# A change to a kernel

A Trainium2 kernel in Tile. Each change is traced through the code before it is run; then its result is given, and at the end why.

## The inputs

From the reference program:

~~~python
kernel_name = 'mk_perceiver_d1_seqx_r2_412ca3'
~~~

The reference program's inputs, by name, type and shape:

~~~text
x: float32 [16, 64, 512]
ctx_1024: float32 [16, 512, 512]
mask_BxS2_bf1: bool [16, 512]
L0_xattn_g_x: float32 [512]
L0_xattn_b_x: float32 [512]
L0_xattn_g_l: float32 [512]
L0_xattn_b_l: float32 [512]
L0_xattn_w_q: float32 [512, 512]
L0_xattn_w_kv: float32 [512, 1024]
L0_xattn_w_out: float32 [512, 512]
L0_xattn_g_o: float32 [512]
L0_xattn_b_o: float32 [512]
L0_attn_Wq: float32 [512, 512]
L0_attn_Wk: float32 [512, 512]
L0_attn_Wv: float32 [512, 512]
L0_attn_Wo: float32 [512, 512]
L0_attn_lambda_q1: float32 [32]
L0_attn_lambda_k1: float32 [32]
L0_attn_lambda_q2: float32 [32]
L0_attn_lambda_k2: float32 [32]
L0_attn_ln_w: float32 [64]
L0_attn_ln_b: float32 [64]
L0_ffn_w_gate: float32 [1408, 512]
L0_ffn_w_up: float32 [1408, 512]
L0_ffn_w_down: float32 [512, 1408]
~~~

## The kernel

This version passes the check below. Parts that the changes do not touch are left out, as marked.

~~~python
# ... lines 1 to 5 stand in the diff
from concourse.masks import make_identity
from concourse._compat import with_exitstack
F32 = mybir.dt.float32
F32R = mybir.dt.float32r
U32 = mybir.dt.uint32
U8 = mybir.dt.uint8
AF = mybir.ActivationFunctionType
ALU = mybir.AluOpType
AX = mybir.AxisListType
PSUM = bass.MemoryType.PSUM
DRAM = bass.MemoryType.DRAM
P = 128
D = 512
KC = D // P
B = 16
S = 64
N = 512
NJ = N // P
NT = B * S // P
FF = 1408
NF = FF // P
BLK = 16
CHUNKS = [(at, min(D, FF - at)) for at in range(0, FF, D)]
MASKED = 3.0e38
BIG = 3.4e38
# ... lines 31 to 36 stand in the diff
def f32(t):
    return t.bitcast(F32)
class Common:
    def __init__(self, ctx, tc):
        nc = tc.nc
        self.tc, self.nc = tc, nc
        const = ctx.enter_context(tc.tile_pool(name="const", bufs=1))
        self.const = const
        self.ident = const.tile([P, P], F32, tag="ident", name="ident")
        make_identity(nc, self.ident)
        self.mhalf = const.tile([P, 8], F32, tag="mhalf", name="mhalf")
        nc.gpsimd.memset(self.mhalf, -0.5)
        self.mmagic = const.tile([P, 1], F32, tag="mmagic", name="mmagic")
        nc.gpsimd.memset(self.mmagic, -MAGIC)
        self.x_mv = const.tile([P, NT, 2], F32, tag="x_mv", name="x_mv")
        self.x = [const.tile([P, D], F32, tag=f"x{t}", name=f"x{t}") for t in range(NT)]
        self.small = ctx.enter_context(tc.tile_pool(name="small", bufs=4))
        self.slots = ctx.enter_context(tc.tile_pool(name="slots", bufs=1))
        self.ps_mm = ctx.enter_context(tc.tile_pool(name="ps_mm", bufs=3, space=PSUM))
# ... lines 56 to 61 stand in the diff
        return self.ps_mm.tile([P, D], F32, tag="mm", name=name)
    def tr(self, name):
        return self.ps_tr.tile([P, D], F32, tag="tr", name=name)
    def product(self, ps, parts, ks, start=True, stop=True):
        terms = [(0, 2), (0, 3), (1, 2)]
        n, last = 0, len(terms) * len(ks) - 1
        for i, j in terms:
            for k in ks:
                p = parts(k)
                self.nc.tensor.matmul(
                    ps, lhsT=p[i], rhs=p[j], start=start and n == 0, stop=stop and n == last
                )
                n += 1
    def split(self, hi, lo, src, by=None):
        self.nc.scalar.copy(hi, src)
        (by or self.nc.vector).tensor_tensor(lo, src, f32(hi), ALU.subtract)
    def halves(self, raw, hi, lo, src, by=None):
        self.nc.sync.dma_start(raw, src.rearrange("(k p) n -> p k n", p=P))
        for k in range(KC):
            self.split(hi[:, k, :], lo[:, k, :], raw[:, k, :], by)
        return hi, lo
    def rstd(self, var, n, eps, scale, name):
        nc = self.nc
        r = self.small.tile([P, n], F32, tag=f"rstd{n}", name=f"rstd_{name}")
        nc.gpsimd.tensor_scalar(r, var, scale, eps, ALU.mult, ALU.add)
        nc.gpsimd.tensor_tensor(r, r, self.mhalf[:, :n], ALU.pow)
        return r
    def moments(self, src, name, out=None):
        nc = self.nc
        st = self.small.tile([P, 6], F32, tag="st", name=f"st_{name}")
        mv = out if out is not None else self.small.tile([P, 2], F32, tag="mv", name=f"mv_{name}")
        nc.vector.bn_stats(st, src)
        nc.vector.bn_aggr(mv, st)
        r = mv[:, 1:2]
        nc.gpsimd.tensor_scalar(r, r, 1.0, LN_EPS, ALU.mult, ALU.add)
        self.last = nc.gpsimd.tensor_tensor(r, r, self.mhalf[:, :1], ALU.pow).ins
# ... lines 98 to 104 stand in the diff
                pt[:, c * P : (c + 1) * P], src[:, c * P : (c + 1) * P], self.ident
            )
    def fp4(self, pool, w, n, name, by=None, tag="q_e"):
        nc = self.nc
        by = by or nc.vector
        nb = n // BLK
        def blocks(t):
            return t.rearrange("p (n b) -> p n b", b=BLK)
        def spread(t):
            return t.unsqueeze(2).to_broadcast([P, nb, BLK])
        m = self.small.tile([P, nb], F32, tag="q_m", name=f"qm_{name}")
        s = self.small.tile([P, nb], F32, tag="q_s", name=f"qs_{name}")
        e = pool.tile([P, n], F32, tag=tag, name=f"qe_{name}")
        nc.vector.tensor_reduce(m, blocks(w), AX.X, ALU.max, apply_absolute_value=True)
        nc.vector.tensor_scalar(s, m, 1.0 / 6.0, 1e-12, ALU.mult, ALU.max)
        nc.vector.tensor_scalar(m, s, 1.0 + SHADE, None, ALU.mult)
        nc.vector.reciprocal(m, m)
        by.tensor_tensor(blocks(w), blocks(w), spread(m), ALU.mult)
        nc.vector.tensor_scalar(
            e.bitcast(U32), w.bitcast(U32), 0x7F800000, None, ALU.bitwise_and
        )
        nc.scalar.activation(e, e, AF.Relu, bias=self.mmagic, scale=MAGIC)
        nc.vector.scalar_tensor_tensor(w, e, MAGIC, w, ALU.add, ALU.add)
        nc.vector.scalar_tensor_tensor(w, w, MAGIC, e, ALU.subtract, ALU.subtract)
        by.tensor_tensor(blocks(w), blocks(w), spread(s), ALU.mult)
GB = 4
GT = GB // 2
class Scratch:
    def __init__(self, ctx, tc):
        pool = ctx.enter_context(tc.tile_pool(name="scratch", bufs=1, space=DRAM))
        def dram(name, shape):
            return pool.tile(shape, F32, tag=name, name=name)
        self.q = [dram(f"q_d{g}", [P, GB, KC, 2, S]) for g in range(B // GB)]
        self.k = [dram(f"k_d{g}", [P, GB, KC, 2, S]) for g in range(B // GB)]
        self.v = [dram(f"v_d{p}", [P, D]) for p in range(NT)]
        self.mr = [dram(f"mr_d{b}", [1, 2 * N]) for b in range(B)]
        self.gu = {
            (w, c): dram(f"{w}_d{c}", [P, 2, KC, n])
            for w in ("g", "u")
            for c, (_, n) in enumerate(CHUNKS)
        }
        self.dn = [dram(f"d_d{c}", [P, 2, n // P, D]) for c, (_, n) in enumerate(CHUNKS)]
class Quantise:
    def __init__(self, cm, sc, w1, w2, i):
        self.cm, self.sc, self.w1, self.w2 = cm, sc, w1, w2
        self.jobs = [(w, i["w_gate" if w == "g" else "w_up"], n, None) for n in range(NF) for w in "gu"]
        self.jobs += [("d", i["w_down"], r, c) for c in range(len(CHUNKS)) for r in range(KC)]
        self.jobs.reverse()
        self.ready = []
    def quantise(self, count=1):
        for _ in range(min(count, len(self.jobs))):
            job = which, src, r, c = self.jobs.pop()
            at, n = (0, D) if c is None else CHUNKS[c]
            w = self.w2.tile([P, D], F32, tag="tri", bufs=3, name=f"qw_{which}_{r}_{c}")[:, :n]
            self.cm.nc.sync.dma_start(w, src[r * P : (r + 1) * P, at : at + n])
            self.cm.fp4(self.w1, w, n, f"{which}_{r}_{c}")
            self.ready.append((job, w))
    def store(self, count=1):
        cm, nc = self.cm, self.cm.nc
        for _ in range(min(count, len(self.ready))):
            (which, _, r, c), w = self.ready.pop(0)
            nk = KC if c is None else CHUNKS[c][1] // P
            pt = cm.tr(f"qt_{which}_{r}_{c}")
            cm.transpose_chunks(pt, w, nk)
            hl = self.w1.tile([P, 2, KC, P], F32R, tag="q_hl", name=f"qhl_{which}_{r}_{c}")[:, :, :nk, :]
            cm.split(hl[:, 0], hl[:, 1], pt[:, : nk * P].rearrange("p (k n) -> p k n", n=P))
            if which == "d":
                dst = self.sc.dn[c][:, :, :, r * P : (r + 1) * P]
            else:
                cc, off = divmod(r, KC)
                dst = self.sc.gu[which, cc][:, :, :, off * P : (off + 1) * P]
            for h in range(2):
                nc.gpsimd.dma_start(dst[:, h], f32(hl[:, h]))
class Context:
    def __init__(self, cm, sc, i, gx, bx):
        self.cm, self.sc, self.i, self.gx, self.bx = cm, sc, i, gx, bx
        self.nat, self.mv, self.raw, self.mr, self.done = {}, {}, {}, {}, {}
    def load(self, b):
        if b < B:
            self.nat[b] = self.cm.slot(11, f"nat_{b}", F32)
            self.cm.nc.sync.dma_start(self.nat[b], self.i["ctx"][b].rearrange("(p j) d -> p j d", j=NJ))
            self.mv[b] = self.cm.small.tile([P, NJ, 2], F32, tag="cmv", name=f"cmv_{b}")
    def stats(self, b, j):
        if b < B:
            nc = self.cm.nc
            st = self.cm.small.tile([P, 6], F32, tag="st", name=f"cst_{b}_{j}")
            nc.vector.bn_stats(st, self.nat[b][:, j, :])
            nc.vector.bn_aggr(self.mv[b][:, j, :], st)
    def spread(self, b):
        if b >= B:
            return
        cm, nc, mv = self.cm, self.cm.nc, self.mv.pop(b)
        self.nat.pop(b)
        self.raw[b] = cm.slot(10, f"raw_{b}", F32)
        nc.sync.dma_start(self.raw[b], self.i["ctxT"][b].rearrange("(c p) n -> p c n", p=P))
        st = cm.small.tile([P, 2, NJ], F32, tag="mrs", name=f"mrs_{b}")
        nc.gpsimd.tensor_scalar(st[:, 1, :], mv[:, :, 1], 1.0, LN_EPS, ALU.mult, ALU.add)
        nc.gpsimd.tensor_tensor(st[:, 1, :], st[:, 1, :], cm.mhalf[:, :NJ], ALU.pow)
        nc.gpsimd.tensor_copy(st[:, 0, :], mv[:, :, 0])
        with nc.allow_non_contiguous_dma(reason="a few words for each partition"):
            nc.gpsimd.dma_start(self.sc.mr[b].rearrange("o (s p j) -> p (o s) j", s=2, j=NJ), st)
        self.mr[b] = cm.slots.tile([P, 2, N], F32, tag="mr", name=f"mr_{b}")
        nc.sync.dma_start(
            self.mr[b].rearrange("p s t -> p (s t)"), self.sc.mr[b].to_broadcast([P, 2 * N])
        )
    def chunk(self, b, c):
        if b >= B:
            return
        cm, nc = self.cm, self.cm.nc
        if c == 0:
            at = 6 + 2 * (b % 2)
            self.done[b] = cm.slot(at, f"xh_{b}"), cm.slot(at + 1, f"xl_{b}")
        hi, lo = (t[:, c, :] for t in self.done[b])
        t, mr = self.raw[b][:, c, :], self.mr[b]
        g, o = self.gx[:, c : c + 1], self.bx[:, c : c + 1]
        nc.gpsimd.tensor_tensor(t, t, mr[:, 0, :], ALU.subtract)
        nc.vector.scalar_tensor_tensor(t, t, g, mr[:, 1, :], ALU.mult, ALU.mult)
        nc.scalar.activation(hi, t, AF.Identity, bias=o)
        nc.vector.scalar_tensor_tensor(lo, t, o, f32(hi), ALU.add, ALU.subtract)
        if c == KC - 1:
            self.raw.pop(b), self.mr.pop(b)
class CrossWeights:
    def __init__(self, cm, i):
        self.cm, self.i = cm, i
# ... lines 229 to 231 left out
    def load(self, *names):
        nc = self.cm.nc
        with nc.allow_non_contiguous_dma(reason="a vector onto partitions"):
            for name in names:
                t = getattr(self, name.replace("_", ""))
                nc.sync.dma_start(t, self.i[name].rearrange("(c p) -> p c", p=P))
class SelfConstants:
    def __init__(self, cm, i):
        self.cm, self.i = cm, i
        nc, const = cm.nc, cm.const
        self.cos = const.tile([P, HEAD_DIM], F32, tag="cos", name="cos")
        self.sin = const.tile([P, HEAD_DIM], F32, tag="sin", name="sin")
        self.neglam = const.tile([P, 1], F32, tag="neglam", name="neglam")
        self.lnwb = const.tile([P, 2], F32, tag="lnwb", name="lnwb")
    def load(self):
        cm, nc, i = self.cm, self.cm.nc, self.i
        nc.sync.dma_start(self.cos, i["cos"])
        nc.sync.dma_start(self.sin, i["sin"])
        lv = cm.const.tile([P, 4, HEAD_DIM], F32, tag="lv", name="lv")
        for n, name in enumerate(("lq1", "lq2", "lk1", "lk2")):
            nc.sync.dma_start(lv[:, n, :], i[name].partition_broadcast(P))
        nc.vector.tensor_tensor(lv[:, :2, :], lv[:, :2, :], lv[:, 2:, :], ALU.mult)
        dots = cm.const.tile([P, 2], F32, tag="dots", name="dots")
        nc.vector.tensor_reduce(dots, lv[:, :2, :], AX.X, ALU.add)
        nc.scalar.activation(dots, dots, AF.Exp)
        nc.vector.tensor_tensor(self.neglam, dots[:, 1:2], dots[:, 0:1], ALU.subtract)
        nc.vector.tensor_scalar(self.neglam, self.neglam, -LAMBDA_INIT, None, ALU.add)
        with nc.allow_non_contiguous_dma(reason="a vector onto partitions"):
            for n, name in enumerate(("ln_w", "ln_b")):
                for h in range(2):
                    nc.sync.dma_start(
                        self.lnwb[h * S : (h + 1) * S, n : n + 1],
                        i[name].rearrange("(p o) -> p o", o=1),
                    )
        nc.vector.tensor_scalar_mul(self.lnwb, self.lnwb, 1.0 - LAMBDA_INIT)
def latents(tc, cm, sc, i, cw, cx, sa):
    with ExitStack() as ctx:
        _latents(ctx, tc, cm, sc, i, cw, cx, sa)
def _latents(ctx, tc, cm, sc, i, cw, cx, sa):
    nc = tc.nc
    pool = ctx.enter_context(tc.tile_pool(name="l_1", bufs=1, reuse_waits="tile"))
    for p in range(GT):
        nc.sync.dma_start(cm.x[p], i["x"][p * P : (p + 1) * P, :])
    def weight(name, hi, lo, src, by=None):
        for k in range(KC):
            raw = pool.tile([P, D], F32, tag="raw", bufs=6, name=f"raw_{name}_{k}")
            nc.sync.dma_start(raw, src[k * P : (k + 1) * P, :])
            cm.split(hi[:, k, :], lo[:, k, :], raw, by)
        return hi, lo
    wq_h = pool.tile([P, KC, D], F32R, tag="wqh", name="wqh")
    wq_l = pool.tile([P, KC, D], F32R, tag="wql", name="wql")
    w_k = cw.w_k = cm.slot(0, "wkh"), cm.slot(1, "wkl")
# ... lines 284 to 294 stand in the diff
            lns[g] = tuple(
                pool.tile([P, KC, GT * P], F32R, tag=f"ln{h}", bufs=2, name=f"ln{h}_{g}") for h in "hl"
            )
        pt = cm.tr(f"lt_{p}")
        cm.transpose_chunks(pt, zs.pop(p), KC)
# ... lines 300 to 309 stand in the diff
    def by_latent(ps):
        return ps.rearrange("p (b q) -> p b q", q=S)
    def queries(g):
        hi, lo = lns[g]
        st = pool.tile([P, GB, KC, 2, S], F32R, tag="qst", bufs=2, name=f"qst_{g}")
        for m in range(KC):
            cols = slice(m * P, (m + 1) * P)
            ps = cm.mm(f"lq_{g}_{m}")[:, : GT * P]
            cm.product(
                ps, lambda k: (wq_h[:, k, cols], wq_l[:, k, cols], hi[:, k, :], lo[:, k, :]), range(KC)
            )
            src = by_latent(ps)
            nc.scalar.mul(st[:, :, m, 0, :], src, S**-0.5)
            nc.vector.scalar_tensor_tensor(
                st[:, :, m, 1, :], src, S**-0.5, f32(st[:, :, m, 0, :]), ALU.mult, ALU.subtract
            )
        nc.gpsimd.dma_start(sc.q[g], f32(st))
    def keys(g):
        hi, lo = lns[g]
        st = pool.tile([P, GB, KC, 2, S], F32R, tag="kst", bufs=1, name=f"kst_{g}")
        for m in range(KC):
            cols = slice(m * P, (m + 1) * P)
            ps = cm.mm(f"lk_{g}_{m}")[:, : GT * P]
            cm.product(
                ps,
# ... lines 335 to 337 left out
            cm.split(st[:, :, m, 0, :], st[:, :, m, 1, :], by_latent(ps))
        nc.gpsimd.dma_start(sc.k[g], f32(st))
    def values(g):
        hi, lo = lns[g]
        for n in range(GT):
            p = g * GT + n
            rows = slice(n * P, (n + 1) * P)
            ps = cm.mm(f"lv_{p}")
            cm.product(
                ps,
                lambda k: (hi[:, k, rows], lo[:, k, rows], w_v[0][:, k, :], w_v[1][:, k, :]),
                range(KC),
            )
# ... lines 351 to 361 stand in the diff
    for g in range(last + 1):
        nxt = range((g + 1) * GT, min((g + 2) * GT, NT))
        for p in nxt:
            nc.sync.dma_start(cm.x[p], i["x"][p * P : (p + 1) * P, :])
        if g == 0:
            with tc.issue_after(cm.last):
# ... lines 368 to 376 stand in the diff
        values(g)
        if g == 0:
            for j in range(NJ):
                cx.stats(0, j)
            cx.spread(0)
            cx.load(1)
# ... lines 383 to 390 stand in the diff
    cx.spread(1)
    cx.load(2)
def cross_attention(tc, cm, sc, i, cw, cx, w1, w2, att):
    nc = tc.nc
    quant = Quantise(cm, sc, w1, w2, i)
    w_k, w_v, w_o = cw.w_k, cw.w_v, cw.w_o
    masks, qs = [], []
    for e in range(2):
# ... lines 399 to 437 stand in the diff
            ps,
            lambda k: (w_k[0][:, k, cols], w_k[1][:, k, cols], hi[:, k, :], lo[:, k, :]),
            range(KC),
        )
        kT = (w1, w2)[m % 2].tile([P, 2, N + S], F32R, tag=f"kT{m % 2}", name=f"kT_{b}_{m}")
        cm.split(kT[:, 0, ctx_cols], kT[:, 1, ctx_cols], ps)
        nc.vector.tensor_copy(kT[:, :, lat_cols], f32(st["kl"][:, m, :, :]))
        st["k", m] = kT
    def values(b, t):
        hi, lo = cx.done[b]
        cols = slice(t * P, (t + 1) * P)
        ps = cm.mm(f"pv_{b}_{t}")
        cm.product(
            ps,
# ... lines 452 to 454 left out
        v = w1.tile([P, D], F32, tag="v", bufs=4, name=f"v_{b}_{t}")
        nc.scalar.copy(v, ps)
        state[b]["v"].append(v)
    def softmax(b, m):
        st = state[b]
        e = b % 2
        q, kT = qs[e], st.pop(("k", m))
        ps = cm.ps_sim.tile([P, 2, D], F32, tag="sim", name=f"sim_{b}_{m}")
        half = (N + S) // 2
        for h in range(2):
            cols = slice(h * half, (h + 1) * half)
            cm.product(
                ps[:, h, :half],
# ... lines 468 to 511 stand in the diff
            for h in range(2):
                half = slice(h * S, (h + 1) * S)
                at = (2 * m + h) * S
                nc.tensor.matmul(
                    st["av"][half, m, :],
                    lhsT=w[:, half],
# ... lines 518 to 521 left out
    def collect(b):
        p, e = divmod(b, 2)
        st = state.pop(b)
        rt = cm.small.tile([P, KC], F32, tag="rt", name=f"rt_{b}")
        nc.vector.reciprocal(rt, st["tot"])
        if e == 0:
            state["o", p] = w1.tile([P, KC, 2, S], F32, tag="o", bufs=2, name=f"o_{p}")
        o = state["o", p]
        for h in range(2):
            rows = slice(h * S, (h + 1) * S)
            nc.vector.tensor_tensor(
                o[e * S : (e + 1) * S, :, h, :],
                st["av"][rows],
                rt[rows].unsqueeze(2).to_broadcast([S, KC, S]),
                ALU.mult,
            )
# ... lines 538 to 544 stand in the diff
        ol = w2.tile([P, KC, P], F32R, tag="ol", name=f"ol_{p}")
        cm.split(oh, ol, pt.rearrange("p (k n) -> p k n", n=P))
        state["oT", p] = oh, ol
    def out_product(p):
        oh, ol = state.pop(("oT", p))
        po = cm.mm(f"po_{p}")
        cm.product(
            po, lambda k: (oh[:, k, :], ol[:, k, :], w_o[0][:, k, :], w_o[1][:, k, :]), range(KC)
        )
        z = w2.tile([P, D], F32, tag="one", name=f"oz_{p}")
        cm.normalize(z, po, f"o_{p}")
        nc.gpsimd.tensor_tensor(z, z, rows_o["g_o"], ALU.mult)
        nc.gpsimd.tensor_tensor(z, z, rows_o["b_o"], ALU.add)
        nc.gpsimd.tensor_tensor(cm.x[p], cm.x[p], z, ALU.add)
        cm.moments(cm.x[p], f"a_{p}", cm.x_mv[:, p, :])
    begin(0)
    for b in range(B):
        done = (b - 2) // 2 if b >= 2 and b % 2 == 0 else None
        for m in range(KC):
            keys(b, m)
            if m >= 1:
                softmax(b, m - 1)
# ... lines 567 to 575 stand in the diff
        begin(b + 1)
        for t in range(NJ):
            values(b, t)
            if t == 0:
                softmax(b, KC - 1)
            if t <= 1:
                turn(b, t + 2)
            if t == 2:
# ... lines 584 to 590 stand in the diff
            att.begin()
        for m in range(KC):
            weigh(b, m)
        collect(b)
    att.project(0, "Wq")
    out_turn(NT - 1)
    att.project(0, "Wk")
    out_product(NT - 1)
class SelfAttention:
    def __init__(self, cm, i, sa, w1, w2):
        self.cm, self.nc, self.i, self.sa, self.w1, self.w2 = cm, cm.nc, i, sa, w1, w2
        self.k_bd, self.w_bd, self.W, self.st = [], [], {}, {}
# ... lines 603 to 605 left out
    def weight(self, name, at):
        cm = self.cm
        raw = cm.slot(10, f"{name}r", F32)
        self.W[name] = cm.halves(
            raw, cm.slot(at, f"{name}h"), cm.slot(at + 1, f"{name}l"), self.i[name], self.nc.gpsimd
        )
    def begin(self):
        cm, w1 = self.cm, self.w1
        self.k_bd.append(self.zeros(cm.slot(11, "k_bd0", F32, (P, 2, KC, 4, S))))
        self.weight("Wq", 6)
        self.weight("Wk", 0)
        for n in range(2):
            tag = ("four1", "kT0")[n]
            self.w_bd.append(self.zeros(w1.tile([P, 8, P], F32, tag=tag, name=f"w_bd{n}")))
        self.norm(0)
        self.norm(1)
        self.turn(0)
        self.weight("Wv", 8)
        self.weight("Wo", 2)
        self.k_bd.append(self.zeros(cm.slot(4, "k_bd1", F32, (P, 2, KC, 4, S))))
    def rope(self, ps, name):
        nc, w1, sa = self.nc, self.w1, self.sa
        G = D // HEAD_DIM
        cos = sa.cos.unsqueeze(1).to_broadcast([P, G, HEAD_DIM])
        sin = sa.sin.rearrange("p (n two) -> p n two", two=2)
        pairs = ps.rearrange("p (g n two) -> p g n two", g=G, two=2)
        c = w1.tile([P, D], F32, tag="prT", bufs=4, name=f"rc_{name}")
        s = w1.tile([P, D], F32, tag="o", bufs=2, name=f"rs_{name}")
        turned = s.rearrange("p (g n two) -> p g n two", g=G, two=2)
        def by_head(t):
            return t.rearrange("p (g n) -> p g n", g=G)
        nc.vector.tensor_tensor(by_head(c), by_head(ps), cos, ALU.mult)
# ... lines 638 to 646 left out
    def norm(self, t):
        cm = self.cm
        z = self.w2.tile([P, D], F32, tag="tri", bufs=3, name=f"z_{t}")
        cm.normalize(z, cm.x[t], f"a_{t}", cm.x_mv[:, t, :])
        self.st["z", t] = z
    def turn(self, t):
        cm, w2 = self.cm, self.w2
        pt = cm.tr(f"zt_{t}")
        cm.transpose_chunks(pt, self.st.pop(("z", t)), KC)
        zh = w2.tile([P, KC, P], F32R, tag="two_h", bufs=2, name=f"zh_{t}")
        zl = w2.tile([P, KC, P], F32R, tag="two_l", bufs=2, name=f"zl_{t}")
        cm.split(zh, zl, pt.rearrange("p (k n) -> p k n", n=P))
        self.st["zT", t] = zh, zl
    def project(self, t, name):
        zh, zl = self.st["zT", t]
        ps = self.cm.mm(f"{name}_{t}")
# ... lines 663 to 672 left out
    def turn_qk(self, t):
        cm, nc = self.cm, self.nc
        pt = cm.tr(f"kt_{t}")
        cm.transpose_chunks(pt, self.st.pop(("Wk", t)), KC)
        for s in range(4):
            rows = slice(s * 32, (s + 1) * 32)
            dst = self.k_bd[t % 2][rows, :, :, s, :].rearrange("p e c t -> p c e t")
            nc.scalar.copy(dst, pt[rows].rearrange("p (c e t) -> p c e t", c=KC, e=2))
        pt = cm.tr(f"qt_{t}")
        cm.transpose_chunks(pt, self.st.pop(("Wq", t)), KC)
        qT = self.w1.tile([P, KC, P], F32, tag="q_e", name=f"qT_{t}")
        nc.scalar.copy(qT, pt.rearrange("p (k n) -> p k n", n=P))
        self.st["qT", t] = qT
    def scores(self, t):
        qT = self.st.pop(("qT", t))
        ps = self.cm.ps_sim.tile([P, KC, 4 * S], F32, tag="sim", name=f"sc_{t}")
        for c in range(KC):
            for e in range(2):
                rows = slice(e * S, (e + 1) * S)
# ... lines 692 to 699 left out
    def softmax(self, t):
        nc, small = self.nc, self.cm.small
        sc = self.st.pop(("sc", t))
        def spread(a):
            return a.unsqueeze(2).to_broadcast([P, 16, S])
# ... lines 705 to 708 left out
        nc.scalar.activation(ex, ex, AF.Exp, scale=HEAD_DIM**-0.25)
# ... lines 710 to 712 left out
        second = sm.rearrange("p (h c) -> p h c", c=2)[:, :, 1]
        nc.vector.tensor_scalar_mul(second, second, self.sa.neglam)
        nc.vector.tensor_tensor(ex, ex, spread(sm), ALU.mult)
        both = ex.rearrange("p (h c) t -> p h c t", c=2)
        for e, by in enumerate((nc.vector, nc.gpsimd)):
            rows = slice(e * S, (e + 1) * S)
            by.tensor_tensor(
                self.w_bd[t % 2][rows, :, rows], both[rows, :, 0, :], both[rows, :, 1, :], ALU.add
            )
    def turn_w(self, t):
        cm, nc = self.cm, self.nc
        wb = self.w_bd[t % 2]
        wbT = self.w2.tile([P, 8, P], F32, tag="four0", name=f"wbT_{t}")
        for g in range(2):
            half = slice(4 * g, 4 * g + 4)
            pt = cm.tr(f"wt_{t}_{g}").rearrange("p (h n) -> p h n", n=P)
            for h in range(4):
                nc.tensor.transpose(pt[:, h, :], wb[:, 4 * g + h, :], cm.ident)
            nc.scalar.copy(wbT[:, half, :], pt)
        self.st["wT", t] = wbT
    def weigh(self, t):
        cm, nc = self.cm, self.nc
        v, wbT = self.st.pop(("v", t)), self.st.pop(("wT", t))
# ... lines 736 to 744 left out
        o = self.w1.tile([P, 8, S], F32, tag="oh", name=f"on_{t}")
        nc.scalar.activation(o, po, AF.Square)
        ms = cm.small.tile([P, 8], F32, tag="ms", name=f"ms_{t}")
        nc.vector.tensor_reduce(ms, o, AX.X, ALU.add)
        r = cm.rstd(ms, 8, RMS_EPS, 1.0 / S, f"o_{t}")
        nc.vector.tensor_tensor(o, po, r.unsqueeze(2).to_broadcast([P, 8, S]), ALU.mult)
        self.st["o", t] = o
    def turn_o(self, t):
        cm, nc, sa = self.cm, self.nc, self.sa
        o = self.st.pop(("o", t))
        pt = cm.tr(f"ot_{t}")
        cm.transpose_chunks(pt, o.rearrange("p h d -> p (h d)"), KC)
        oT = self.w2.tile([P, KC, P], F32, tag="ol", name=f"oT_{t}")
        nc.scalar.activation(
            oT,
            pt.rearrange("p (k n) -> p k n", n=P),
            AF.Identity,
# ... lines 762 to 769 stand in the diff
    def out(self, t):
        cm = self.cm
        oh, ol = self.st.pop(("oT", t))
        ps = cm.mm(f"wo_{t}")
        wh, wl = self.W["Wo"]
        cm.product(
            ps, lambda k: (oh[:, k, :], ol[:, k, :], wh[:, k, :], wl[:, k, :]), range(KC)
        )
        self.nc.vector.tensor_tensor(cm.x[t], ps, cm.x[t], ALU.add)
    def rest(self, then):
        for n in range(NT + 3):
            now = n < NT
            if 0 < n < NT:
                self.project(n, "Wq")
            if 0 <= n - 2 < NT:
                self.weigh(n - 2)
            if 0 < n < NT:
                self.project(n, "Wk")
            if n + 1 < NT:
                self.turn(n + 1)
            if 0 <= n - NT < 2:
# ... lines 791 to 796 stand in the diff
            if 0 <= n - 2 < NT:
                self.turn_o(n - 2)
            if now:
                self.scores(n)
                self.softmax(n)
            if 0 <= n - 1 < NT:
                self.turn_w(n - 1)
            if n + 2 < NT:
                self.norm(n + 2)
class FeedForward:
    def __init__(self, tc, cm, sc, w2, out):
        self.tc, self.cm, self.nc, self.sc, self.w2, self.out = tc, cm, tc.nc, sc, w2, out
        self.W, self.st = {}, {}
        self.steps = [(t, c) for t in range(2) for c in range(2)] + [(t, 2) for t in range(2)]
        self.steps += [(t, c) for t in range(2, NT) for c in range(len(CHUNKS))]
    def weights(self, c, pool=None):
        at = {
            ("g", 0): (10, 5),
            ("u", 0): (6, 7),
            ("d", 0): (0, 1),
            ("g", 1): (8, 9),
            ("u", 1): (11, 4),
            ("d", 1): (2, 3),
        }
        for w in ("g", "u", "d"):
            src = self.sc.dn[c] if w == "d" else self.sc.gu[w, c]
            for h in range(2):
                shape = list(src.shape)[:1] + list(src.shape)[2:]
                name = f"{w}T{c}{h}"
                if pool is None:
                    t = self.cm.slot(at[w, c][h], name, F32R, shape)
                else:
                    t = pool.tile(shape, F32R, tag=name, name=name)
                self.nc.sync.dma_start(f32(t), src[:, h])
                self.W[w, c, h] = t
    def norm(self, t):
        cm, w2 = self.cm, self.w2
        z = w2.tile([P, D], F32, tag=("g_o", "b_o")[t % 2], name=f"fz_{t}")
        cm.normalize(z, cm.x[t], f"f_{t}")
        cm.fp4(w2, z, D, f"x_{t}", self.nc.gpsimd, tag="one")
        self.st["z", t] = z
    def turn(self, t):
# ... lines 839 to 845 stand in the diff
        t, c = s
        xh, xl = self.st["x", t]
        wh, wl = self.W[w, c, 0], self.W[w, c, 1]
        self.cm.product(
            ps, lambda k: (xh[:, k, :], xl[:, k, :], wh[:, k, :], wl[:, k, :]), range(KC)
        )
    def gate(self, n, s):
        cm = self.cm
        t, c = s
        width = CHUNKS[c][1]
        if n % 2:
            both = cm.ps_sim.tile([P, 2, D], F32, tag="sim", name=f"gu_{t}_{c}")
            self.st["gu", s] = [both[:, w, :width] for w in range(2)]
        else:
            self.st["gu", s] = [cm.mm(f"{w}_{t}_{c}")[:, :width] for w in "gu"]
        self.half(s, "g", self.st["gu", s][0])
    def up(self, s):
        nc, w2 = self.nc, self.w2
        t, c = s
        width = CHUNKS[c][1]
        pg, pu = self.st.pop(("gu", s))
        self.half(s, "u", pu)
        h = w2.tile([P, D], F32, tag="tri", bufs=3, name=f"h_{t}_{c}")[:, :width]
        nc.scalar.activation(h, pg, AF.Silu)
        nc.vector.tensor_tensor(h, pu, h, ALU.mult)
        self.cm.fp4(w2, h, width, f"h_{t}_{c}", tag="one")
        self.st["h", s] = h
    def turn_h(self, s):
        cm, w2 = self.cm, self.w2
# ... lines 875 to 877 left out
        pt = cm.tr(f"ht_{t}_{c}")
        cm.transpose_chunks(pt, self.st.pop(("h", s)), nk)
        hh = w2.tile([P, KC, P], F32R, tag="two_h", bufs=2, name=f"hh_{t}_{c}")[:, :nk, :]
        hl = w2.tile([P, KC, P], F32R, tag="two_l", bufs=2, name=f"hl_{t}_{c}")[:, :nk, :]
        cm.split(hh, hl, pt[:, :n].rearrange("p (k n) -> p k n", n=P))
        self.st["hT", s] = hh, hl
    def down(self, s):
        cm, nc = self.cm, self.nc
        t, c = s
        nk = CHUNKS[c][1] // P
        last = c == len(CHUNKS) - 1
        if c == 0:
            if t == 1:
                self.st["dn", t] = cm.mm(f"dn_{t}")
            else:
                self.st["dn", t] = cm.ps_av.tile([P, D], F32, tag="av", name=f"dn_{t}")
        ps = self.st["dn", t]
        hh, hl = self.st.pop(("hT", s))
        wh, wl = self.W["d", c, 0], self.W["d", c, 1]
        cm.product(
            ps,
# ... lines 899 to 901 left out
            stop=last,
        )
        if last:
            y = self.w2.tile([P, D], F32, tag="ol", name=f"y_{t}")
            nc.vector.tensor_tensor(y, ps, cm.x[t], ALU.add)
            nc.sync.dma_start(self.out[t * P : (t + 1) * P, :], y)
    def before(self, n):
        if n == 0:
            self.weights(0)
# ... lines 911 to 918 stand in the diff
        if s:
            self.gate(n, s)
        if 0 <= n - 2 < len(self.steps):
            self.turn_h(self.steps[n - 2])
        if s:
            self.up(s)
            if s in ((0, 0), (1, 0)) or (s[1] == 2 and 2 <= s[0] < NT - 2):
                self.norm(s[0] + 2)
        if 0 <= n - 3:
            self.down(self.steps[n - 3])
# ... lines 929 to 937 stand in the diff
    cm = Common(ctx, tc)
    sc = Scratch(ctx, tc)
    cw = CrossWeights(cm, i)
    cx = Context(cm, sc, i, cw.gx, cw.bx)
    sa = SelfConstants(cm, i)
    latents(tc, cm, sc, i, cw, cx, sa)
    w2 = ctx.enter_context(tc.tile_pool(name="work_2", bufs=1, reuse_waits="tile"))
    ff = FeedForward(tc, cm, sc, w2, out)
    with tc.tile_pool(name="work_1", bufs=1, reuse_waits="tile") as w1:
        att = SelfAttention(cm, i, sa, w1, w2)
        cross_attention(tc, cm, sc, i, cw, cx, w1, w2, att)
        att.rest(ff.before)
    ff.rest(ctx.enter_context(tc.tile_pool(name="f_w", bufs=1, reuse_waits="tile")))
_INS = {
    "x": "x",
    "ctx": "ctx_1024",
    "mask": "mask_BxS2_bf1",
    "g_x": "L0_xattn_g_x",
    "b_x": "L0_xattn_b_x",
    "g_l": "L0_xattn_g_l",
    "b_l": "L0_xattn_b_l",
    "w_q": "L0_xattn_w_q",
# ... lines 960 to 977 left out
def _rope_tables():
    import numpy as np
# ... lines 980 to 1011 left out
~~~

## The check

Each version is built for the chip and then run in the instruction-level simulator with its race detector on. The run must end, and the outputs must be finite and agree with the reference within bounds. A version can fail by a data race, a semaphore race, a deadlock, NaN or inf, wrong values, a read of memory that it has not written, or a refusal by the build. The simulator fills memory that was never written with NaN and refuses most reads of bytes that still belong to an earlier tile. Tile gives a tile its slot at its first write; tiles of one tag take their slots in the order in which the code first writes them, while other ready work may be reordered; a deadlock over slots is found when the kernel is built.

## Change 1, to the kernel above

~~~diff
--- before.py
+++ after.py
@@ -1,5 +1,5 @@
 import math
-from contextlib import ExitStack
+from contextlib import ExitStack, contextmanager
 import concourse.bass as bass
 import concourse.tile as tile
 from concourse import mybir
@@ -31,6 +31,7 @@
 LN_EPS = 1e-5
 RMS_EPS = 1e-8
 HEAD_DIM = 32
+BEHIND = 300
 LAMBDA_INIT = 0.8 - 0.6 * math.exp(-0.3 * 12)
 MAGIC = 1.5 * 2.0**22
 SHADE = 2.0**-21
@@ -56,6 +57,11 @@
         self.ps_tr = ctx.enter_context(tc.tile_pool(name="ps_tr", bufs=2, space=PSUM))
         self.ps_sim = ctx.enter_context(tc.tile_pool(name="ps_sim", bufs=1, space=PSUM))
         self.ps_av = ctx.enter_context(tc.tile_pool(name="ps_av", bufs=1, space=PSUM))
+    @contextmanager
+    def behind(self, by):
+        self.tc.cur_priority += by
+        yield
+        self.tc.cur_priority -= by
     def slot(self, n, name, dt=F32R, shape=(P, KC, D)):
         return self.slots.tile(list(shape), dt, tag=f"s{n}", name=name)
     def mm(self, name):
@@ -98,7 +104,9 @@
         return mv
     def normalize(self, dst, src, name, mv=None):
         mv = self.moments(src, name) if mv is None else mv
-        self.nc.vector.tensor_scalar(dst, src, mv[:, 0:1], mv[:, 1:2], ALU.subtract, ALU.mult)
+        return self.nc.vector.tensor_scalar(
+            dst, src, mv[:, 0:1], mv[:, 1:2], ALU.subtract, ALU.mult
+        ).ins
     def transpose_chunks(self, pt, src, n):
         for c in range(n):
             self.nc.tensor.transpose(
@@ -284,11 +292,13 @@
     w_v = cw.w_v = cm.slot(2, "wvh"), cm.slot(3, "wvl")
     cw.w_o = cm.slot(4, "woh"), cm.slot(5, "wol")
     lns, zs = {}, {}
-    def norm(p):
-        z = pool.tile([P, D], F32, tag="lz", bufs=3, name=f"lz_{p}")
-        cm.normalize(z, cm.x[p], f"la_{p}")
-        cm.normalize(z, z, f"lb_{p}")
-        zs[p] = z
+    def norm(*tiles):
+        for p in tiles:
+            zs[p] = pool.tile([P, D], F32, tag="lz", bufs=4, name=f"lz_{p}")
+            cm.normalize(zs[p], cm.x[p], f"la_{p}")
+        for p in tiles:
+            last = cm.normalize(zs[p], zs[p], f"lb_{p}")
+        return last
     def turn(p):
         g, n = divmod(p, GT)
         if n == 0:
@@ -300,10 +310,7 @@
         ln = pool.tile([P, KC, P], F32, tag="ln", bufs=2, name=f"ln_{p}")
         for k in range(KC):
             src, scale, bias = pt[:, k * P : (k + 1) * P], cw.gl[:, k : k + 1], cw.bl[:, k : k + 1]
-            if g == 0 and k % 2:
-                nc.vector.tensor_scalar(ln[:, k, :], src, scale, bias, ALU.mult, ALU.add)
-            else:
-                nc.scalar.activation(ln[:, k, :], src, AF.Identity, bias=bias, scale=scale)
+            nc.scalar.activation(ln[:, k, :], src, AF.Identity, bias=bias, scale=scale)
         hi, lo = (t[:, :, n * P : (n + 1) * P] for t in lns[g])
         nc.vector.tensor_copy(hi, ln)
         nc.vector.tensor_tensor(lo, ln, f32(hi), ALU.subtract)
@@ -351,11 +358,9 @@
             vst = pool.tile([P, D], F32, tag="vst", bufs=2, name=f"vst_{p}")
             nc.scalar.copy(vst, ps)
             nc.gpsimd.dma_start(sc.v[p], vst)
-    cw.load("g_l", "b_l")
-    for n in range(GT):
-        norm(n)
-    weight("wq", wq_h, wq_l, i["w_q"])
-    cw.load("g_x", "b_x")
+    with tc.issue_after(norm(*range(GT))):
+        weight("wq", wq_h, wq_l, i["w_q"])
+    cw.load("g_l", "b_l", "g_x", "b_x")
     for n in range(GT):
         turn(n)
     last = NT // GT - 1
@@ -368,9 +373,9 @@
                 weight("wk", *w_k, i["w_kv"][:, :D], nc.gpsimd)
                 weight("wv", *w_v, i["w_kv"][:, D:], nc.gpsimd)
             cx.load(0)
+        if nxt:
+            norm(*nxt)
         queries(g)
-        for p in nxt:
-            norm(p)
         keys(g)
         for p in nxt:
             turn(p)
@@ -383,8 +388,9 @@
         elif g == 1:
             weight("wo", *cw.w_o, i["w_out"], nc.gpsimd)
         elif g == 2:
-            for c in range(KC):
-                cx.chunk(0, c)
+            with tc.issue_after(cm.last):
+                for c in range(KC):
+                    cx.chunk(0, c)
             sa.load()
     for j in range(NJ):
         cx.stats(1, j)
@@ -399,39 +405,37 @@
         t = (w2, w1)[e].tile([P, KC, 2, P], F32R, tag=f"four{e}", name=f"q{e}")
         nc.gpsimd.memset(f32(t), 0.0)
         qs.append(t)
-        t = w1.tile([P, N + S], F32, tag=f"mask{e}", name=f"mask{e}")
+        t = w1.tile([P, S + N + S], F32, tag=f"mask{e}", name=f"mask{e}")
         nc.gpsimd.memset(t, 0.0)
         masks.append(t)
     rows_o = {}
     for name in ("g_o", "b_o"):
         rows_o[name] = w2.tile([P, D], F32, tag=name, name=name)
         nc.gpsimd.dma_start(rows_o[name], i[name].partition_broadcast(P))
-    def columns_of(e):
-        return slice(S * (1 - e), S * (1 - e) + N), slice(N * e, N * e + S)
+    def columns_of(m):
+        return (slice(S, S + N), slice(0, S)) if m % 2 else (slice(0, N), slice(N, N + S))
     state = {}
     def begin(b):
         if b >= B:
             return
         p, e = divmod(b, 2)
         g, n = divmod(b, GB)
-        ctx_cols, _ = columns_of(e)
         mu = w1.tile([P, N], U8, tag="mu", name=f"mu_{b}")
         nc.sync.dma_start(mu, i["mask"][b : b + 1, :].to_broadcast([P, N]))
-        nc.vector.tensor_scalar(masks[e][:, ctx_cols], mu, 1.0, MASKED, ALU.subtract, ALU.mult)
+        nc.vector.tensor_scalar(masks[e][:, S : S + N], mu, 1.0, MASKED, ALU.subtract, ALU.mult)
         for h in range(2):
             rows = slice(h * S, (h + 1) * S)
             nc.sync.dma_start(f32(qs[e][rows, :, :, rows]), sc.q[g][rows, n])
         kl = w2.tile([P, KC, 2, S], F32R, tag="two_h", bufs=2, name=f"kl_{b}")
         nc.sync.dma_start(f32(kl), sc.k[g][:, n])
-        if e == 0:
-            vl = w2.tile([P, D], F32, tag="two_l", bufs=2, name=f"vl_{p}")
-            nc.sync.dma_start(vl, sc.v[p])
-            state["vl", p] = vl
-        state[b] = dict(kl=kl, v=[], tot=cm.small.tile([P, KC], F32, tag="tot", name=f"tot_{b}"))
+        vl = w2.tile([P, D], F32, tag="two_l", bufs=2, name=f"vl_{b}")
+        for h in range(2):
+            nc.sync.dma_start(vl[h * S : (h + 1) * S, :], sc.v[p][e * S : (e + 1) * S, :])
+        state[b] = dict(kl=kl, vl=vl, v=[], tot=cm.small.tile([P, KC], F32, tag="tot", name=f"tot_{b}"))
     def keys(b, m):
         hi, lo = cx.done[b]
         st = state[b]
-        ctx_cols, lat_cols = columns_of(b % 2)
+        ctx_cols, lat_cols = columns_of(m)
         cols = slice(m * P, (m + 1) * P)
         ps = cm.mm(f"pk_{b}_{m}")
         cm.product(
@@ -468,44 +472,47 @@
                 lambda k: (q[:, m, 0, :], q[:, m, 1, :], kT[:, 0, cols], kT[:, 1, cols]),
                 range(1),
             )
-        pr = w1.tile([P, N + S], F32, tag="pr", bufs=4, name=f"pr_{b}_{m}")
+        if m % 2 == 0:
+            st["pr"] = w1.tile([P, 2, N + S], F32, tag="pr", bufs=2, name=f"pr_{b}_{m}")
+        pr = st["pr"][:, m % 2, :]
+        first = S * (1 - m % 2)
+        mask = masks[e][:, first : first + N + S]
         least = cm.small.tile([P, 1], F32, tag="least", name=f"least_{b}_{m}")
         def two(t):
             return t.rearrange("p (h n) -> p h n", h=2)
         nc.vector.tensor_tensor_reduce(
-            two(pr), ps[:, :, :half], two(masks[e]), -1.0, BIG, ALU.add, ALU.min, least
+            two(pr), ps[:, :, :half], two(mask), -1.0, BIG, ALU.add, ALU.min, least
         )
         nc.scalar.activation(
             pr, pr, AF.Exp, bias=least, scale=-1.0, accum_out=st["tot"][:, m : m + 1]
         )
-        st["pr", m] = pr
+        st["pr", m] = st["pr"]
     def turn(b, m):
         st = state[b]
-        ctx_cols, _ = columns_of(b % 2)
-        pr = st["pr", m]
+        ctx_cols, _ = columns_of(m)
+        pr = st["pr", m][:, m % 2, :]
         prT = w1.tile([P, NJ, P], F32, tag="prT", bufs=4, name=f"prT_{b}_{m}")
         pt = cm.tr(f"prt_{b}_{m}")
         cm.transpose_chunks(pt, pr[:, ctx_cols], NJ)
         nc.scalar.copy(prT, pt.rearrange("p (j q) -> p j q", q=P))
         st["prT", m] = prT
     def turn_latents(b):
-        st, e = state[b], b % 2
-        rows = slice(e * S, (e + 1) * S)
-        prl = w1.tile([P, KC, P], F32, tag="prl", name=f"prl_{b}")
-        pt = cm.tr(f"prlt_{b}").rearrange("p (m q) -> p m q", q=P)
-        for m in range(KC):
-            pr = st.pop(("pr", m))
-            nc.tensor.transpose(pt[:, m, :], pr[:, e * (N - S) : e * (N - S) + P], cm.ident)
-        nc.scalar.copy(prl[rows], pt[rows])
-        st["prl"] = prl[rows]
+        st = state[b]
+        prl = w1.tile([P, 2, P], F32, tag="prl", name=f"prl_{b}")
+        pt = cm.tr(f"prlt_{b}")[:, : 2 * P].rearrange("p (n q) -> p n q", q=P)
+        for n in range(2):
+            pr = st.pop(("pr", 2 * n)).rearrange("p m t -> p (m t)")
+            st.pop(("pr", 2 * n + 1))
+            nc.tensor.transpose(pt[:, n, :], pr[:, N : N + P], cm.ident)
+        nc.scalar.copy(prl, pt)
+        st["prl"] = prl
     def weigh(b, m):
-        p, e = divmod(b, 2)
         st = state[b]
         prT = st.pop(("prT", m))
         if m == 0:
             st["av"] = cm.ps_av.tile([P, KC, S], F32, tag="av", name=f"av_{b}")
-        rows = slice(e * S, (e + 1) * S)
-        lat = (st["prl"][:, m, :], state["vl", p][rows])
+        rows = slice(m % 2 * S, (m % 2 + 1) * S)
+        lat = (st["prl"][rows, m // 2, :], st["vl"][rows])
         pairs = [(prT[:, j, :], st["v"][j]) for j in range(NJ - 1)]
         pairs += [lat, (prT[:, NJ - 1, :], st["v"][NJ - 1])]
         for n, (w, v) in enumerate(pairs):
@@ -538,7 +545,6 @@
         cx.done.pop(b)
     def out_turn(p):
         o = state.pop(("o", p))
-        state.pop(("vl", p))
         pt = cm.tr(f"ot_{p}")
         cm.transpose_chunks(pt, o.rearrange("p m h d -> p (m h d)"), KC)
         oh = w1.tile([P, KC, P], F32R, tag="oh", name=f"oh_{p}")
@@ -567,9 +573,9 @@
             if m >= 2:
                 turn(b, m - 2)
             cx.chunk(b + 1, m)
-            if m == 1 and done is not None:
+            if m == 2 and done is not None:
                 out_turn(done)
-            if m == 2 and done is not None:
+            if m == 3 and done is not None:
                 out_product(done)
             if m >= 1:
                 quant.store()
@@ -584,7 +590,8 @@
                 turn_latents(b)
             cx.stats(b + 2, t)
             if t < (3 if b % 4 == 0 else 2):
-                quant.quantise()
+                with cm.behind(BEHIND):
+                    quant.quantise()
         cx.spread(b + 2)
         cx.load(b + 3)
         if b == B - 1:
@@ -762,8 +769,8 @@
             bias=sa.lnwb[:, 1:2],
             scale=sa.lnwb[:, 0:1],
         )
-        oh = self.w1.tile([P, KC, P], F32R, tag="pr", bufs=4, name=f"oh_{t}")
-        ol = self.w1.tile([P, KC, P], F32R, tag="pr", bufs=4, name=f"ol_{t}")
+        oh = self.w1.tile([P, KC, P], F32R, tag="pr", bufs=2, name=f"oh_{t}")
+        ol = self.w1.tile([P, KC, P], F32R, tag="pr", bufs=2, name=f"ol_{t}")
         nc.scalar.copy(oh, oT)
         nc.gpsimd.tensor_tensor(ol, oT, f32(oh), ALU.subtract)
         self.st["oT", t] = oh, ol
@@ -791,6 +798,8 @@
                 then(n - NT)
             if 0 <= n - 3:
                 self.out(n - 3)
+            if n == NT + 1:
+                then(2)
             if now:
                 self.turn_qk(n)
                 self.project(n, "Wv")
@@ -839,7 +848,7 @@
         cm, w2 = self.cm, self.w2
         pt = cm.tr(f"xt_{t}")
         cm.transpose_chunks(pt, self.st.pop(("z", t)), KC)
-        both = w2.tile([P, 2, KC, P], F32R, tag=("kT1", "four0")[t % 2], name=f"fx_{t}")
+        both = w2.tile([P, 2, KC, P], F32R, tag=("kT1", "fx1")[t % 2], name=f"fx_{t}")
         cm.split(both[:, 0], both[:, 1], pt.rearrange("p (k n) -> p k n", n=P))
         self.st["x", t] = both[:, 0], both[:, 1]
     def half(self, s, w, ps):
@@ -911,8 +920,9 @@
             self.norm(0)
             self.norm(1)
             self.turn(0)
-        else:
+        elif n == 1:
             self.weights(1)
+            self.turn(1)
         self.step(n)
     def step(self, n):
         s = self.steps[n] if n < len(self.steps) else None
@@ -929,9 +939,8 @@
         if s and (s == (1, 2) or (s[1] == 1 and 2 <= s[0] < NT - 1)):
             self.turn(s[0] + 1)
     def rest(self, pool):
-        self.turn(1)
         self.weights(2, pool)
-        for n in range(2, len(self.steps) + 3):
+        for n in range(3, len(self.steps) + 3):
             self.step(n)
 @with_exitstack
 def kernel_body(ctx: ExitStack, tc: tile.TileContext, i: dict, out: bass.AP):
~~~

### Trace

1. The hunks in order.
- Imports, `BEHIND`, `behind`: shifts `tc.cur_priority`.
- `normalize` returns `.ins`.
- `norm(*tiles)`: tag `lz`, bufs 3 to 4.
- Latent `turn`: all chunks on ScalarE.
- `wq` under `issue_after`; `cw.load` merged after it.
- `norm(*nxt)` moved before `queries(g)`.
- `cx.chunk(0, c)` under `issue_after(cm.last)`.
- `mask{e}` 576 to 640 columns; `columns_of` keyed on `m`; `vl` per batch, tag `two_l`.
- `pr` becomes `[P,2,576]`, bufs 2; `turn`, `turn_latents`, `weigh` reindexed; `prl` `[P,2,P]`; row tile of the latent matmul into `av` follows `m`.
- `vl` pop removed.
- `out_turn` and `out_product` one `m` later.
- `quantise` under `behind`.
- `oh`/`ol` on tag `pr`, bufs 2.
- `then(2)` at `n == NT + 1`.
- New tag `fx1`.
- `turn(1)` moved into `before(1)`; `rest` starts at 3.

2. `lz` slots. For g=0: lz_0, lz_1 are consumed by `turn` before the loop; lz_2, lz_3 are written before `queries(0)` and turned after `keys(0)`. For g=2: lz_6, lz_7. For g=3 `nxt` is `range(8, 8)`, empty, and `if nxt` skips the call, so `last` is never unbound. Four slots suffice. `gl`/`bl` are first read in `turn`, after `cw.load`.

3. `issue_after` edges point to instructions traced earlier, so they add no cycle by themselves. The new edge for `wq` holds only VectorE work behind the last normalize. Priority changes the order of ready work, not dependencies. In the `w1` pool `q_e` has one slot, and `store` is traced after the `fp4` that writes its `w`.

4. Mask against column layout. Even m: `first = 64`, mask window 64:640, so window 0:512 is the context mask and 512:576 is the zero tail. `columns_of` gives context 0:512 and latents 512:576, which matches. Odd m: `first = 0`, window 0:64 zero, 64:576 context mask. `columns_of` gives latents 0:64 and context 64:576. All 640 columns are memset first. `kT` uses the same `columns_of(m)`, and so does `turn`.

5. `turn_latents`. Flat `pr` is 1152 wide. `pr[:, N : N + P]` is 512:640: 512:576 holds the latents of m=2n and 576:640 is columns 0:64 of m=2n+1, its latents. After the transpose, partitions 0:64 belong to even m and 64:128 to odd m. `weigh` reads `prl[rows, m // 2, :]` with `rows` at `m % 2 * S`, which agrees. `vl` carries batch b's 64 rows in both halves, so `lhsT` and `rhs` start on the same partition. It runs at t=2, after `softmax(b, 3)` at t=0, so every byte is written. The copy reads only the 256 PSUM columns written.

6. `pr` slots. Each batch writes two tiles, pr_b_0 and pr_b_2. Both are last read in `turn_latents(b)`, before `softmax(b+1, 0)`. `st["pr", m]` keeps the tile for `turn(b, 0)` at m=2 and `turn(b, 1)` at m=3, although `softmax(b, 2)` rebinds `st["pr"]` at m=3. In self-attention `oh_t`/`ol_t` fill both slots. Within iteration n, `self.out(n - 3)` precedes `self.turn_o(n - 2)`, so the pair is freed by earlier code.

7. `two_l` slots. `begin(b + 1)` writes vl_{b+1} while vl_b lives until `weigh(b)`; vl_{b-1} is already finished. At b=15, `begin(16)` returns. vl_14 is free and vl_15 is live, so `zl_0` in `att.begin()` takes the free slot. `zl_1` comes after `weigh(15)`. Two slots hold.

8. Is there a bank conflict on `av`? `av` is `[128, 4, 64]` fp32, 1 KiB, one bank. The Trainium skill, page "PSUM — Partial Sum Buffer", states that two TensorE writes from different row tiles of one tiling mode into one bank × quadrant collide. Before the change, all K=64 matmuls of one `av` tile used row `e * S`. Now m=0 and m=2 use rows 0:64, and m=1 and m=3 use rows 64:128, into the same bank and quadrants, with only queue order between them.

9. What lies between them? The order is `pairs += [lat, (prT[:, NJ - 1, :], st["v"][NJ - 1])]`. After the two latent matmuls of m=0 come two K=128 matmuls of j=3. Three K=128 pairs of m=1 follow, then the latent pair of m=1. That is eight full-row matmuls between differing 64-row tiles. The page "TensorE: Matmul & The Clock Gate" states that matmuls start and end in program order and that weight loads overlap when row groups differ. A full-row matmul shares rows with both tiles, so the two 64-row tiles are never neighbours in program order. A 64-row tile at row 64 next to a full-row matmul already occurred for odd b. The start and stop flags are left out (lines 518 to 521). The conflict is closed by the interposed matmuls, with some residual risk.

10. `out_turn` and `out_product`. Tag `o` has bufs 2: o_p is consumed at b=2p+2, m=2, and o_{p+1} is first written at `collect(2p+2)`. `one`, `oh` and `ol` follow in program order. `cx.done` and `x_mv[:, 0..1]` are ready long before use.

11. Feed-forward reorder, NT=8. At n=8, `before(0)` runs `step(0)`, (0,0), with `norm(2)` onto tag `g_o`, freed by `turn(0)`. At n=9, `before(1)` runs `weights(1)`, `turn(1)` and `step(1)`, (0,1). Then `self.out(6)` runs and `then(2)` runs `step(2)`, (1,0). `weights(1)` puts d1 on slots 2 and 3, which hold `Wo` until `out(7)` at n=10. That DMA waits; its first reader is `down((0,1))` in step 4, traced later. No sync DMA that `out(7)` needs follows it.

12. Why the new tag, and is a cycle left? wbT_7 (`four0`) is written at n=8 and read by `weigh(7)` at n=9 before `then(1)`; `fx1` is fresh either way. In `step(2)`, the gate takes two `mm` tiles. Steps 0 and 2 use `mm`, and wo_6 is consumed earlier. Both tiles are freed in `up`, so wo_7 gets a slot. `norm(3)` reads x[3], which is final, onto `b_o`, freed by `turn(1)`. `tri`: h00, h01, h10, with h00 turned first. `two_h` holds hh00 until step 3, and nothing else at n=10 uses it. `turn_o(7)` takes `pr` after `out(6)`. `down((0,0))` takes `av` in step 3, after po_7 is consumed. No cycle appears.

13. Space per partition. `fx1` adds 2·4·128·4 = 4096 bytes in `w2`. The masks add 2·256 = 512 bytes. `pr` is unchanged: 4·2304 = 2·4608 = 9216. `prl` drops 1024. Net growth is 3584 bytes with `w1` and 4096 bytes with `f_w`. `lz` adds 2048 bytes in `l_1`. Fixed part: 12 slots × 8 KiB + `mr` 4 + x 16 = 116 KiB, plus about 4 KiB small. Printed `w2` tags sum to about 36 KiB and `w1` to about 44 KiB, roughly 199 KiB. `f_w` is 6 × 6 KiB = 36 KiB, 191 KiB in total. For `l_1`: raw 12, wq 16, lnh/lnl 16, lz 8, ln 4, qst 16, kst 8, vst 4 = 84 KiB, about 204 KiB with the fixed part, roughly 209,000 bytes against about 212,992 usable. The left-out lines prevent an exact total; the printed tiles fit.

14. Weighing. The indices agree, and no slot cycle was found. The possible faults, in order, are a bank conflict on `av` from alternating row tiles, then SBUF space in `l_1`. The riskiest new access is the latent matmul into `av`, closed by the `pairs +=` line that keeps full-row matmuls between row tiles. The version is expected to pass.

Verdict before the run: it passes the check (chance of passing: 70 in 100).

### Result

The version failed with a data race.

~~~text
PsumBankConflict: PSUM bank conflict (core 0): PE WRITE(av_0_1498) and the earlier PE WRITE(av_0_1498) both use PSUM bank 7, partitions 0-31, and nothing orders them: the earlier instruction is PE instruction #657 and engine PE is only synchronized with PE instructions through #650. PSUM collision: two Tensor Engine matmuls from different row tiles (stationary operands at SBUF partitions 0 and 64, tiling mode 64x64) write the same PSUM bank quadrant (partitions 0-63 and 0-63) without ordering. The PE array runs different row tiles of one tiling mode concurrently; on trn2 this is NRT error 1004 (PSUM_COLLISION) at 4 or more fp32 columns per matmul and silently wrong sums at 1-2 columns.
Prior Instruction I-1505 :  PE Matmult wait:S[Activation_49]>=114 out=[dt.float32@av_0_1498_set:[[256, 64], [1, 64]]] in=[dt.float32@vl_0_1193_set:[[512, 64], [1, 64]], dt.float32@prl_0_1445_set:[[256, 64], [1, 64]]] start_tensor_calc=False stop_tensor_calc=False tile_size=(64, 64) tile_position=(0, 0) 
Current Instruction I-1515 :  PE Matmult wait:S[DMAHW4_49]>=112 out=[dt.float32@av_0_1498_set+64:[[256, 64], [1, 64]]] in=[dt.float32@vl_0_1193_set+32896:[[512, 64], [1, 64]], dt.float32@prl_0_1445_set+16384:[[256, 64], [1, 64]]] start_tensor_calc=False stop_tensor_calc=False tile_size=(64, 64) tile_position=(64, 0) 
~~~

## Trying a fix

Step 8 names this fault: the latent matmuls into `av_0`, bank 7, with `tile_position` (0, 0) and (64, 0). Step 9's interposed matmuls did not count as ordering; PE is synchronized only through #650, before #657. Both parities need one row tile. Zeroing unused blocks of `vl` permits K=128.

~~~diff
--- before.py
+++ after.py
@@ -430,6 +430,9 @@
         nc.sync.dma_start(f32(kl), sc.k[g][:, n])
         vl = w2.tile([P, D], F32, tag="two_l", bufs=2, name=f"vl_{b}")
+        nc.gpsimd.memset(vl, 0.0)
         for h in range(2):
-            nc.sync.dma_start(vl[h * S : (h + 1) * S, :], sc.v[p][e * S : (e + 1) * S, :])
+            dst = vl[h * S : (h + 1) * S, :].rearrange("p (c t n) -> p c t n", t=2, n=P)
+            src = sc.v[p][e * S : (e + 1) * S, :].rearrange("p (c t n) -> p c t n", t=2, n=P)
+            nc.sync.dma_start(dst[:, :, h, :], src[:, :, h, :])
         state[b] = dict(kl=kl, vl=vl, v=[], tot=cm.small.tile([P, KC], F32, tag="tot", name=f"tot_{b}"))
     def keys(b, m):
@@ -512,6 +515,5 @@
         if m == 0:
             st["av"] = cm.ps_av.tile([P, KC, S], F32, tag="av", name=f"av_{b}")
-        rows = slice(m % 2 * S, (m % 2 + 1) * S)
-        lat = (st["prl"][rows, m // 2, :], st["vl"][rows])
+        lat = (st["prl"][:, m // 2, :], st["vl"])
         pairs = [(prT[:, j, :], st["v"][j]) for j in range(NJ - 1)]
         pairs += [lat, (prT[:, NJ - 1, :], st["v"][NJ - 1])]
~~~

Every latent matmul now spans 128 rows, like those with `prT`, so no two row tiles meet in `av`. Even `m` reads `vl` columns filled only in rows 0:64, odd `m` those filled only in rows 64:128; the other parity's finite weights meet zeros. Tile sizes do not grow. The new memset precedes the DMAs in the same slot and should be ordered by Tile. The main risk is a later fault hidden by this early stop, for example in the feed-forward reorder. Chance of passing: 84 in 100.

The patched version passed the check.

The run confirms the combined patch; the patched version was not run on a chip. It cures the fault: no 64-row tile writes `av` in the cross-attention `weigh`. The columns that it fills rest on the `rhs` line of that function, which is left out; the message agrees with them, since `vl_0_1193_set+32896` is row 64, column 128, the value of `at` for m=1, h=0. It gives up an independent `vl` load, since both DMAs now follow a Pool memset, and half of each latent contraction multiplies zeros. "Both parities need one row tile" is too strong: a real wait or separate banks would also serve, though the printed PSUM pools already take all eight banks. The printed code shows no other place to mend.

## Why change 1 failed

The Trainium skill, page "PSUM — Partial Sum Buffer", gives the deciding rule: different row tiles of one tiling mode must not write one bank quadrant unsynchronised. Before the change `rows` followed `e`, so each `av` tile had one 64-row tile, and `collect`'s VectorE read separated batches. The page reports such collisions as error 1004 on trn2; whether these writes overlap on a chip was not run.

The trace in hindsight. Step 8 had the right bank, rule and row tiles; step 9 dismissed them: "The conflict is closed by the interposed matmuls". It took program order across full-row matmuls for the ordering that the rule requires. The pages it cited give start and end order, and the PSUM page leaves synchronisation between row tiles to software. The printed `weigh` has only matmuls between the latent pairs of m=0 and m=1, with no wait on the earlier write.

Step 9's count of eight is right, but it runs from m=0, h=1, which writes other quadrants; nine matmuls lie between the reported h=0 pair. "Already occurred for odd b" concerned two tiling modes, not two row tiles of one mode. Step 14 repeated the false closure.

The other fault that step 14 named, SBUF space, did not arise: the failing and the patched version both built. The `l_1` sum of 84 KiB recounts correctly. Step 13's figure of about 44 KiB for `w1` is too low: the printed tags sum to 52 KiB (four1 4, masks 5, mu 0.5, kT0 4.5, v 8, pr 9, prT 8, prl 1, o 4, oh 2, q_e 2, q_hl 4), and those of `w2` to 34.5 KiB. That phase comes to about 206.7 KiB, not 199, so it is tighter than the `l_1` phase.

To carry over. When a change makes the row tile of a stationary operand of 32 or 64 rows vary among matmuls of one tiling mode that write one PSUM bank quadrant, look for a real wait between those matmuls, or give each row tile its own bank. Full-row matmuls between them in program order did not count as ordering here.
